# A change to a kernel

A Trainium2 kernel in raw Bass. Each change is traced through the code before it is run; then its result is given, and at the end why.

## The inputs

The reference program's inputs, by name, type and shape:

~~~text
x: float32 [16, 64, 512]
ctx_4096: float32 [16, 64, 512]
pos_BxS2: int32 [16, 64]
mask_BxSxS2_ik0: int32 [16, 64, 64]
L0_xattn_Wq: float32 [64, 64]
L0_xattn_bq: float32 [64]
L0_xattn_Wk: float32 [64, 64]
L0_xattn_bk: float32 [64]
L0_xattn_Wv: float32 [64, 64]
L0_xattn_bv: float32 [64]
L0_xattn_Wo: float32 [64, 64]
L0_xattn_bo: float32 [64]
L0_ffn_gate_w: float32 [512, 8]
L0_ffn_expert_w: float32 [8, 512, 512]
L1_ffn_gate_w: float32 [512, 8]
L1_ffn_up_w: float32 [512, 1024]
L1_ffn_down_w: float32 [1024, 512]
L1_ffn_fc1_w: float32 [512, 256]
L1_ffn_fc2_w: float32 [256, 512]
L1_ffn_expert_w: float32 [256, 256]
L1_ffn_ln_gamma: float32 [512]
L1_ffn_ln_beta: float32 [512]
L2_xattn_Wq: float32 [512, 4096]
L2_xattn_Wk: float32 [512, 1024]
L2_xattn_Wv: float32 [512, 1024]
L2_xattn_Wo: float32 [4096, 512]
L2_ffn_weight: float32 [512, 512]
L2_ffn_bias: float32 [512]
L2_ffn_centroids: float32 [64, 512]
L2_ffn_assignments: int32 [512]
L3_xattn_Wq: float32 [512, 512]
L3_xattn_bq: float32 [512]
L3_xattn_Wk: float32 [512, 512]
L3_xattn_bk: float32 [512]
L3_xattn_Wv: float32 [512, 512]
L3_xattn_bv: float32 [512]
L3_xattn_interference: float32 [16, 4, 4]
L3_xattn_amp: float32 [1]
L3_xattn_Wo: float32 [512, 512]
L3_xattn_bo: float32 [512]
L3_ffn_c1_w: float32 [16, 512]
L3_ffn_c2_w: float32 [1792, 16]
L3_ffn_w1: float32 [1792, 512]
L3_ffn_w2t: float32 [1792, 512]
~~~

## The kernel

This version passes the check below. Parts that the changes do not touch are left out, as marked.

~~~python
from contextlib import ExitStack
import numpy as np
import concourse.bass as bass
from concourse import mybir
F32 = mybir.dt.float32
F32R = mybir.dt.float32r
I32 = mybir.dt.int32
U32 = mybir.dt.uint32
ALU = mybir.AluOpType
ACT = mybir.ActivationFunctionType
AX = mybir.AxisListType.X
P = 128
B, S, D = 16, 64, 512
NT = B * S // P
# ... lines 15 to 19 left out
H0, WIN = 8, 16
HD0 = S // H0
PADL = WIN // 2
KW = D + WIN - 1
# ... lines 24 to 107 left out
X, XT, CT, C, CONST = 0, 4096, 8192, 12288, 16384
# ... lines 109 to 111 left out
R = (SMALL + 1024 + 7) // 8 * 8
# ... lines 113 to 119 left out
    def __init__(self, sem, base=0, total=None):
        self.sem, self.base, self.total = sem, base, total
# ... lines 122 to 124 left out
class Machine:
# ... lines 126 to 130 left out
        self.bank = ctx.enter_context(nc.psum_tensor("banks", [P, 8, 512], F32))
# ... lines 132 to 136 left out
    def sem(self, name, total=None):
        if self.fresh:
            self.fresh -= 1
            s = Sem(self.ctx.enter_context(self.nc.semaphore(name)), 0, total)
        else:
            old = self.spare.pop(0)
            s = Sem(old.sem, old.base + old.total, total)
        if total:
            self.spare.append(s)
        return s
    def buf(self, name, at, words, dtype=F32):
        assert at + words <= WORDS and at % 8 == 0
        return self.nc.alloc_sbuf_tensor_at(name, [P, words], dtype, offset=self.at + 4 * at)
    def use(self, name, words, split=0):
        self.words = words
        self.plain = self.buf(name, R, words)
        self.split = self.buf(name + "_split", R + words, split, F32R) if split else None
    def f(self, at, n, *shape):
        if at < R:
            t = self.A[:, at:at + n]
        elif at < R + self.words:
            t = self.plain[:, at - R:at - R + n]
        else:
            return self.r(at, n, *shape).bitcast(F32)
        return shaped(t, shape)
    def r(self, at, n, *shape):
        at -= R + self.words
        assert at >= 0
        return shaped(self.split[:, at:at + n], shape)
    def const(self, name):
        lo, hi = CONST_AT[name]
        return self.A[:, CONST + lo:CONST + hi]
    def load(self, sp, to, src, sem, part=P):
        sp.dma_start(self.f(to, src.shape[-1])[0:part, :], src).then_inc(sem.sem, 16)
    def own(self, v, ins):
        ins.then_inc(self.vector_self.sem, 1)
        self.vector_own += 1
        v.wait_ge(*self.vector_self(self.vector_own))
    def moments(self, v, norm, t):
        f = self.f
        self.own(v, v.bn_stats(f(STAT + 6 * t, 6), f(X + t * D, D)))
        ins = v.bn_aggr(f(MEAN + 2 * t, 2), f(STAT + 6 * t, 6))
        if t % 4 == 3:
            self.own(v, ins)
            var = f(MEAN + 2 * (t - 3), 8, 4, 2)[:, :, 1]
            v.tensor_scalar(f(RSTD + t - 3, 4), var, EPS, None, ALU.add).then_inc(self.var_done.sem, 1)
    def rsqrt(self, g, norm):
        if norm == 0:
            g.wait_ge(*self.half_set(1))
        for h in range(2):
            self.rsqrt_half(g, norm, h)
    def rsqrt_half(self, g, norm, h):
        f = self.f
        g.wait_ge(*self.var_done(2 * norm + h + 1))
        g.tensor_tensor(f(RSTD + 4 * h, 4), f(RSTD + 4 * h, 4), f(HALVES, 4), ALU.pow).then_inc(self.rstd_done.sem, 1)
    def scale(self, v, norm, xn):
        f = self.f
        for t in range(NT):
            if t % 4 == 0:
                v.wait_ge(*self.rstd_done(2 * norm + t // 4 + 1))
            v.tensor_scalar(f(xn + t * D, D), f(X + t * D, D), f(MEAN + 2 * t, 1), f(RSTD + t, 1), ALU.subtract,
                            ALU.mult).then_inc(self.xn_done.sem, 1)
def mm(pe, dst, lhsT, rhs, k=0, n=1):
    return pe.matmul(dst, lhsT=lhsT, rhs=rhs, start=(k == 0), stop=(k == n - 1))
def mm3(pe, dst, lhsT, rhs, k, n):
    for x, (i, j) in enumerate(((0, 0), (0, 1), (1, 0))):
        s = pe.matmul(dst, lhsT=lhsT[i], rhs=rhs[j], start=(k == 0 and x == 0), stop=(k == n - 1 and x == 2))
    return s
def turn4(m, pe, b, src):
    for c in range(DC):
        s = pe.transpose(m.bank[:, b, c * P:(c + 1) * P], src[:, c * P:(c + 1) * P], m.const("ident"))
    return s
def attn0(m):
    f, r, A, bank, dram = m.f, m.r, m.A, m.bank, m.dram
    Q0, K0, V0 = XT, R, R + NT * KW
    TOP, PROD = V0 + NT * KW, CT
    DOTS = TOP + D
    ATT = DOTS + WIN * D
    SELT = ATT + 2 * WIN * D
    AV, PAIRS, SUM = K0, 4, PROD
    m.use("window", 2 * NT * KW + (1 + WIN) * D, 2 * WIN * D + 2 * P)
    w0_in, x_in, c_in, const_in = (m.sem(n) for n in ("w0_in", "x_in", "c_in", "const_in"))
    pads_set, proj_mm, proj_out = (m.sem(n, k) for n, k in (("pads_set", 4), ("proj_mm", 24), ("proj_out", 24)))
    prod_v, prod_g, dots_mm, dots_out = (
        m.sem(n, k) for n, k in (("prod_v", 80), ("prod_g", 48), ("dots_mm", 128), ("dots_out", 16)))
    top_done, sub_v, sub_g, exp_done = (
        m.sem(n, k) for n, k in (("top_done", 1), ("sub_v", 2), ("sub_g", 2), ("exp_done", 4)))
    sum_done, att_v, att_g, hi_done = (
# ... lines 225 to 231 stand in the diff
    ON_G = (1, 4, 6)
    ON_V = tuple(t for t in range(NT) if t not in ON_G)
    cuts = [slice(c * P, (c + 1) * P) for c in range(4)]
    order = (1, 0, 3, 2)
    scale0 = HD0 ** -0.5
    bias0 = f(W0 + 4 * P, 4)
    dots = f(DOTS, WIN * D, WIN, D)
    hi, lo = r(ATT, WIN * D, WIN, D), r(ATT + WIN * D, WIN * D, WIN, D)
    def over_w(at, cut):
        return f(at, D)[:, cut].unsqueeze(1).broadcast_to([P, WIN, P])
    def sync(sp):
        m.load(sp, W0, dram["w0"], w0_in)
        m.load(sp, X, dram["x"], x_in)
        m.load(sp, C, dram["c"], c_in)
        m.load(sp, CONST, dram["const"], const_in)
    def tensor(pe):
        pe.wait_ge(*w0_in(16))
        pe.wait_ge(*c_in(16))
        for n, (j, t) in enumerate(todo):
            if n >= 8:
                pe.wait_ge(*proj_out(n - 7))
            if j == 0:
                pe.wait_ge(*m.xn_done(t + 1))
            src = XT if j == 0 else C
            mm(pe, bank[:, n % 8, :], f(W0 + j * P, P), f(src + t * D, D)).then_inc(proj_mm.sem, 1)
        pe.wait_ge(*const_in(16))
        pe.wait_ge(*proj_out(24))
        at = CONST + CONST_AT["selw"][0] + P - 16
        for w in range(WIN):
            if w >= 2:
                pe.wait_ge(*dots_out(w - 1))
            for t in range(NT):
                if t in ON_G:
                    pe.wait_ge(*prod_g(w * len(ON_G) + ON_G.index(t) + 1))
                else:
                    pe.wait_ge(*prod_v(w * len(ON_V) + ON_V.index(t) + 1))
                sel = A[:, at - 16 * (t % 2):at - 16 * (t % 2) + 32]
                mm(pe, bank[t // 2 * 32:t // 2 * 32 + 32, w % 2, :], sel, f(PROD + t * D, D), t % 2,
                   2).then_inc(dots_mm.sem, 1)
        pe.wait_ge(*low_v(3))
        pe.wait_ge(*low_g(1))
        def to_out(k):
            t = k // (WIN // 2)
            pe.wait_ge(*pair_done(k + 1))
            if k % (WIN // 2) == 0 and t >= 2:
                pe.wait_ge(*add_done(t - 1))
            mm(pe, bank[:, 4 + t % 2, :], f(W0 + 3 * P, P), f(AV + 2 * (k % PAIRS) * D, D), k % (WIN // 2),
               WIN // 2).then_inc(out_mm.sem, 1)
        for n in range(NT * WIN):
# ... lines 281 to 288 stand in the diff
            s.then_inc(wide_mm.sem, 1)
            if n % 2 and n >= 5:
                to_out((n - 5) // 2)
        to_out(NT * WIN // 2 - 2)
        to_out(NT * WIN // 2 - 1)
    def vector(v):
        v.wait_ge(*x_in(16))
        for t in range(NT):
            m.moments(v, 0, t)
        m.scale(v, 0, XT)
        v.wait_ge(*proj_out(24))
        v.wait_ge(*pads_set(4))
        v.memset(f(TOP, D), -3e38)
        for w in range(WIN):
            for t in ON_V:
                if w:
                    v.wait_ge(*dots_mm(NT * (w - 1) + t + 1))
                v.tensor_tensor(f(PROD + t * D, D), f(Q0 + t * D, D), f(K0 + t * KW + w, D),
                                ALU.mult).then_inc(prod_v.sem, 1)
            if w % 2:
                for u in (w - 2, w - 1):
                    if u >= 0:
                        v.wait_ge(*dots_out(u + 1))
                        m.own(v, v.tensor_tensor(f(TOP, D), f(TOP, D), f(DOTS + u * D, D), ALU.max))
        v.wait_ge(*dots_out(WIN))
        s = v.tensor_tensor(f(TOP, D), f(TOP, D), f(DOTS + (WIN - 1) * D, D), ALU.max)
        s.then_inc(top_done.sem, 1)
        v.wait_ge(*top_done(1))
        for c in (1, 3):
            v.tensor_tensor(dots[:, :, cuts[c]], dots[:, :, cuts[c]], over_w(TOP, cuts[c]),
                            ALU.subtract).then_inc(sub_v.sem, 1)
        for c in order:
            cut = cuts[c]
            v.wait_ge(*exp_done(c + 1))
            m.own(v, v.tensor_reduce(f(SUM, D)[:, cut], dots[:, :, cut].rearrange("p w t -> p t w"), axis=AX, op=ALU.add))
            s = v.reciprocal(f(SUM, D)[:, cut], f(SUM, D)[:, cut])
            s.then_inc(sum_done.sem, 1)
            if c in (1, 2):
                v.wait_ge(*sum_done(order.index(c) + 1))
                v.tensor_tensor(dots[:, :, cut], dots[:, :, cut], over_w(SUM, cut), ALU.mult).then_inc(att_v.sem, 1)
        for n, c in enumerate(order):
            if c != 2:
# ... lines 331 to 344 stand in the diff
        v.wait_ge(*out_mm((t + 1) * WIN // 2))
        x = f(X + t * D, D)
        v.scalar_tensor_tensor(x, bank[:, 4 + t % 2, :], bias0[:, 3:4], x, ALU.add, ALU.add).then_inc(add_done.sem, 1)
    def pool(g):
        g.memset(f(HALVES, NT), -0.5).then_inc(m.half_set.sem, 1)
        for at in (K0, V0):
            kv = f(at, NT * KW, NT, KW)
            g.memset(kv[:, :, 0:PADL], 0.0).then_inc(pads_set.sem, 1)
            g.memset(kv[:, :, PADL + D:KW], 0.0).then_inc(pads_set.sem, 1)
        m.rsqrt(g, 0)
        g.wait_ge(*proj_out(24))
        g.wait_ge(*pads_set(4))
        for w in range(WIN):
            for t in ON_G:
                if w:
                    g.wait_ge(*dots_mm(NT * (w - 1) + t + 1))
                g.tensor_tensor(f(PROD + t * D, D), f(Q0 + t * D, D), f(K0 + t * KW + w, D),
                                ALU.mult).then_inc(prod_g.sem, 1)
        g.wait_ge(*top_done(1))
        for c in (0, 2):
            g.tensor_tensor(dots[:, :, cuts[c]], dots[:, :, cuts[c]], over_w(TOP, cuts[c]),
                            ALU.subtract).then_inc(sub_g.sem, 1)
        for c in (0, 3):
            g.wait_ge(*sum_done(order.index(c) + 1))
            g.tensor_tensor(dots[:, :, cuts[c]], dots[:, :, cuts[c]], over_w(SUM, cuts[c]), ALU.mult).then_inc(att_g.sem, 1)
        g.wait_ge(*hi_done(4))
        g.tensor_tensor(lo[:, :, cuts[2]], dots[:, :, cuts[2]], hi[:, :, cuts[2]].bitcast(F32),
# ... lines 372 to 378 stand in the diff
        for n, (j, t) in enumerate(todo):
            act.wait_ge(*proj_mm(n + 1))
            to = (Q0 + t * D, K0 + t * KW + PADL, V0 + t * KW + PADL)[j]
            act.activation(f(to, D), bank[:, n % 8, :], ACT.Identity, bias=bias0[:, j:j + 1]).then_inc(proj_out.sem, 1)
        for w in range(WIN):
            act.wait_ge(*dots_mm(NT * (w + 1)))
            act.activation(f(DOTS + w * D, D), bank[:, w % 2, :], ACT.Copy).then_inc(dots_out.sem, 1)
        for c, cut in enumerate(cuts):
            if c % 2:
                act.wait_ge(*sub_v(c // 2 + 1))
            else:
                act.wait_ge(*sub_g(c // 2 + 1))
            act.activation(dots[:, :, cut], dots[:, :, cut], ACT.Exp, scale=scale0).then_inc(exp_done.sem, 1)
        for n, c in enumerate(order):
            if c in (1, 2):
                act.wait_ge(*att_v(1 if c == 1 else 2))
            else:
                act.wait_ge(*att_g(1 if c == 0 else 2))
            act.activation(hi[:, :, cuts[c]], dots[:, :, cuts[c]], ACT.Copy).then_inc(hi_done.sem, 1)
        for t in range(NT):
            if t >= 2:
                act.wait_ge(*wide_mm(WIN * (t - 1)))
            at = CONST + CONST_AT["selt"][0] + t * P
            act.activation(r(SELT + t % 2 * P, P), f(at, P), ACT.Copy).then_inc(selt_done.sem, 1)
    m.end = add_done(NT)
    return tensor, vector, scalar, pool, sync
def gate_rows(m, act, mm_sem, mm_at, out_sem, to):
    for h in range(2):
        act.wait_ge(*mm_sem(mm_at + h + 1))
        act.activation(m.f(to + h * HALF, HALF)[0:E0, :], m.bank[0:E0, 4 + h, :], ACT.Copy).then_inc(out_sem.sem, 1)
def gate_turn(m, pe, rows_done, turned, to):
    pe.wait_ge(*rows_done(2))
    for t in range(NT):
        s = pe.transpose(m.bank[:, 7, t * E0:(t + 1) * E0], m.f(to + t * P, P)[0:E0, :], m.const("ident")[0:E0, 0:E0])
    s.then_inc(turned.sem, 1)
def ffn0(m):
    f, r, A, bank, dram = m.f, m.r, m.A, m.bank, m.dram
    LOT = DC * D
    XN, WREP = R, R + 4096
    GATE = R + 4096 + 128
    LOG = GATE + 32
    TOP8, IDX, TMP = LOG + 64, LOG + 128, LOG + 192
    STAGED = R + 6144
    XTS = R + 12288
    EXS = XTS + 8192
    GS = EXS + 4096
    m.use("experts", 12288, 16384)
    gate_in, ct_in = m.sem("gate0_in"), m.sem("ct_in")
    expert_in = [m.sem(f"expert_in{j}") for j in range(3)]
    xlo = m.sem("ffn0_xlo", NT)
    ghi, glo, gate_mm, rows_done, gate_turned = (
        m.sem(f"ffn0_{n}", k) for n, k in (("ghi", 1), ("glo", 1), ("gate_mm", 2), ("rows", 2), ("gturned", 1)))
    gap_done, frac_done, wrep_done = m.sem("ffn0_gap", 1), m.sem("ffn0_frac", 1), m.sem("ffn0_wrep", 1)
    ehi, elo, expert_mm = (m.sem(f"ffn0_{n}", k) for n, k in (("ehi", E0), ("elo", E0), ("expert_mm", E0 * NT)))
    x_done = m.sem("ffn0_x")
    start = m.end
    xs = [r(XTS + x * DC * N, DC * N, DC, N) for x in (0, 1)]
    m.ct_in = ct_in
    def es(e, c):
        return [r(EXS + e % 2 * 2 * LOT + x * LOT + c * D, D) for x in (0, 1)]
    def sync(sp):
        sp.wait_ge(*start)
        m.load(sp, GATE, dram["gate0"], gate_in)
        for e in range(3):
            m.load(sp, STAGED + e * LOT, dram["expert0"][:, e * LOT:(e + 1) * LOT], expert_in[e])
        m.load(sp, CT, dram["ct"], ct_in)
        for e in range(3, E0):
            sp.wait_ge(*elo(e - 2))
            m.load(sp, STAGED + e % 3 * LOT, dram["expert0"][:, e * LOT:(e + 1) * LOT], expert_in[e % 3])
    def tensor(pe):
        pe.wait_ge(*start)
        for t in range(NT):
            pe.wait_ge(*m.xn_done(8 + t + 1))
            if t >= 4:
                pe.wait_ge(*xlo(t - 3))
            turn4(m, pe, t % 4, f(XN + t * D, D)).then_inc(m.turned.sem, 1)
        pe.wait_ge(*xlo(NT))
        pe.wait_ge(*glo(1))
        for h in range(2):
            for c in range(DC):
# ... lines 459 to 553 left out
def attn1(m):
    f, A, bank, dram = m.f, m.A, m.bank, m.dram
# ... lines 556 to 562 left out
    wide_mm, q_done, o_mm, x_done = (m.sem(f"attn1_{n}") for n in ("wide_mm", "q", "o_mm", "x"))
# ... lines 564 to 568 left out
    def tensor(pe):
# ... lines 570 to 589 left out
        def widen(t):
# ... lines 591 to 593 left out
            mm(pe, bank[:, t % 2, :], A[:, at:at + P], f(KE, D)).then_inc(wide_mm.sem, 1)
# ... lines 595 to 603 left out
    def vector(v):
# ... lines 605 to 618 left out
        def query(t):
            v.wait_ge(*wide_mm(t + 1))
# ... lines 621 to 650 left out
    f, bank, dram = m.f, m.bank, m.dram
# ... lines 652 to 782 left out
    f, r, bank, dram, nc = m.f, m.r, m.bank, m.dram, m.nc
# ... lines 784 to 1173 left out
    f, bank, dram = m.f, m.bank, m.dram
# ... lines 1175 to 1280 left out
def attn3(m):
    f, A, bank, dram = m.f, m.A, m.bank, m.dram
# ... lines 1283 to 1312 left out
    def tensor(pe):
# ... lines 1314 to 1330 left out
        def feature_rows(w, src, first):
            for i in range(DC * 2):
                T, h, n = i // 2, i % 2, first + i
# ... lines 1334 to 1443 left out
    def scalar(act):
# ... lines 1445 to 1452 left out
        def feature_rows(w, dst, first, done):
            for i in range(DC * 2):
                T, h, n = i // 2, i % 2, first + i
# ... lines 1456 to 1533 left out
    f, bank, dram = m.f, m.bank, m.dram
# ... lines 1535 to 1822 left out
~~~

## The check

Each version is built for the chip and then run in the instruction-level simulator with its race detector on. The run must end, and the outputs must be finite and agree with the reference within bounds. A version can fail by a data race, a semaphore race, a deadlock, NaN or inf, wrong values, a read of memory that it has not written, or a refusal by the build. The simulator fills memory that was never written with NaN and refuses most reads of bytes that still belong to an earlier tile. The race detector takes semaphore waits and drains, with what follows from them, as order. Queue order serves between TensorE's matmuls and transposes, except in the row-tile case below; on another engine it does not order a compute instruction's write after an earlier compute instruction's read, whatever the distance. It also counts as data races, when nothing orders them, two engines on one PSUM bank and 32-partition quadrant, reads included; two matmuls from different row tiles of one tiling mode into one bank and quadrant; and two Pool instructions in which different Q7 cores both read or both write the same 16 partitions, the cores being counted from each operand's start partition. A wait on an engine's compute instruction covers its earlier compute instructions. Most reads of SBUF or PSUM bytes last written under another tensor's name are refused, padding included.

## Change 1, to the kernel above

~~~diff
--- before.py
+++ after.py
@@ -225,7 +225,7 @@
         m.sem(n, k) for n, k in (("sum_done", 4), ("att_v", 2), ("att_g", 2), ("att_hi", 4)))
     low_v, low_g = m.sem("att_low_v", 3), m.sem("att_low_g", 1)
     selt_done, wide_mm, av_done, pair_done, out_mm = (
-        m.sem(n, k) for n, k in (("selt_done", 8), ("wide_mm", 128), ("av_done", 128), ("pair_done", 64),
+        m.sem(n, k) for n, k in (("selt_done", 8), ("wide_mm", 128), ("av_done", 64), ("pair_done", 64),
                                  ("out0_mm", 64)))
     add_done = m.sem("add0_done")
     todo = [(j, t) for t in range(NT) for j in (1, 2)] + [(0, t) for t in range(NT)]
@@ -281,8 +281,8 @@
             t, w = n // WIN, n % WIN
             if w == 0:
                 pe.wait_ge(*selt_done(t + 1))
-            if n >= 4:
-                pe.wait_ge(*av_done(n - 3))
+            if n >= 4 and n % 2 == 0:
+                pe.wait_ge(*av_done(n // 2 - 1))
             for x in (0, 1):
                 s = pe.matmul(bank[:, n % 4, :], lhsT=r(SELT + t % 2 * P, P), rhs=r(ATT + x * WIN * D + w * D, D),
                               start=x == 0, stop=x == 1)
@@ -331,14 +331,17 @@
                 v.wait_ge(*hi_done(n + 1))
                 v.tensor_tensor(lo[:, :, cuts[c]], dots[:, :, cuts[c]], hi[:, :, cuts[c]].bitcast(F32),
                                 ALU.subtract).then_inc(low_v.sem, 1)
-        for n in range(NT * WIN):
-            t, w, k = n // WIN, n % WIN, n // 2
-            v.wait_ge(*wide_mm(n + 1))
+        for k in range(NT * WIN // 2):
+            n = 2 * k
+            t, w = n // WIN, n % WIN
+            v.wait_ge(*wide_mm(n + 2))
             if k >= PAIRS:
                 v.wait_ge(*out_mm(k - PAIRS + 1))
-            v.tensor_tensor(f(AV + n % (2 * PAIRS) * D, D), bank[:, n % 4, :], f(V0 + t * KW + w, D),
+            first = f(V0 + t * KW + w, D)
+            both = bass.AP(first.tensor, first.offset, [list(first.ap[0]), [1, 2], [1, D]])
+            v.tensor_tensor(f(AV + 2 * (k % PAIRS) * D, 2 * D, 2, D), bank[:, n % 4:n % 4 + 2, :], both,
                             ALU.mult).then_inc(av_done.sem, 1)
-            if w == 5 and t:
+            if w == 6 and t:
                 add(v, t - 1)
         add(v, NT - 1)
     def add(v, t):
@@ -372,7 +375,7 @@
                         ALU.subtract).then_inc(low_g.sem, 1)
         for k in range(NT * WIN // 2):
             at = AV + 2 * (k % PAIRS) * D
-            g.wait_ge(*av_done(2 * k + 2))
+            g.wait_ge(*av_done(k + 1))
             g.tensor_tensor(f(at, D), f(at, D), f(at + D, D), ALU.add).then_inc(pair_done.sem, 1)
     def scalar(act):
         act.wait_ge(*w0_in(16))
~~~

### Trace

1. Hunks in order.
- `av_done` total goes from 128 to 64.
- The tensor loop waits on `av_done` only at even n ≥ 4, at value `n // 2 - 1`. It protects banks 0 to 3.
- The vector loop runs over k = 0..63. Each trip waits `wide_mm(n + 2)`, then one multiply covers banks n%4 and n%4+1, a hand-built operand `both` over V0, and both halves of AV slot k%4. The `add` trigger moves from w == 5 to w == 6.
- Pool waits `av_done(k + 1)` instead of `2 * k + 2`.

2. Semaphore total. `sem` makes a reused semaphore begin at `old.base + old.total`, so the declared total must equal the real increments. The new loop has NT*WIN//2 = 8*16/2 = 64 trips, each with one `.then_inc(av_done.sem, 1)`. The total is 64 and matches. The waiters are PE (largest value 126//2-1 = 62) and Pool (largest 64). No other printed line uses this local name. Only vector increments it. Closed by the count.

3. PE bank reuse. Can a matmul write a bank that vector still reads, now that odd n has no wait?
- n = 0..3 fill banks 0..3 with no wait. Their earlier users are the dots and projection reads. PE has passed `proj_out(24)`, and `low_v(3)` comes from vector after `dots_out(WIN)`.
- n = 4 waits `av_done(1)`, which is k=0, the read of banks 0 and 1. n = 5 writes bank 1, released by that same instruction.
- n = 6 waits `av_done(2)`, k=1, banks 2 and 3. Middle: n = 64 waits 31, k=30, n=60,61, banks 0 and 1. Last: n = 126 waits 62, k=61, n=122,123, banks 2 and 3; n = 127 writes bank 3.

Each odd matmul follows the even one's wait in the PE stream, so it too starts after the release.

4. Vector read of PSUM. `wide_mm(n + 2)`: k=0 waits 2, k=1 waits 4, k=63 waits 128, the exact total. The matmul of n+1 is the second of the pair, and its completion covers n. While vector reads banks 0,1, PE may write banks 2,3 or, in `to_out`, banks 4 and 5. Never the same bank. `n % 4` is 0 or 2, so the slice never runs beyond bank 3.

5. Is a two-bank read legal? The Trainium skill's page Advanced Engine Details and Errata says that trn2 allows one instruction to read several PSUM banks. The one-bank limit is for a matmul output. The input is fp32 at an aligned start. Only `bank` is a PSUM input; `both` and the output are in SBUF, so the rule of at most one PSUM tensor input holds. Each operand has the partition dim and two free dims, [2, 512].

6. The operand `both`. `first` is `plain[:, ...]` with D words, and the new pattern keeps `first.ap[0]` as the partition dim, then `[1, 2]`, `[1, D]`. Element (i, d) is V0 + t*KW + w + i + d, which is what the old code read at w+i. The largest offset is w=14, i=1, d=511: 526 = KW-1 with KW = 8·0+512+16-1 = 527. It stays in tile t's row segment. Later steps are one element, so no partition step is implied. The overlap is between reads only; a source that repeats elements is already in `over_w`, which broadcasts. The tensor name remains `window`.

7. Are those V0 words written? `proj_out(24)` and `pads_set(4)` are waited by vector before the dots loop; act writes the centre and Pool the 8 left and 7 right pads (8+512+7 = 527). Complete coverage.

8. The output. `f(AV + 2 * (k % PAIRS) * D, 2 * D, 2, D)`: AV = K0 = R; slots at 0, 1024, 2048, 3072, end 4096 words, below 8*527 = 4216, so it does not touch V0. It lies in `plain`. Old address n%8*D for n=2k and 2k+1 equals the two halves. The body of `shaped` is left out; the same helper is called elsewhere with two-part shapes such as `WIN, D`.

First writes over K0: vector's own reads finished through prod_v, `dots_mm` and `dots_out(WIN)`; Pool's through prod_g and the same chain.

9. Slot reuse. k=4 waits `out_mm(1)`: matmul 0 has read slot 0, and it waited `pair_done(1)`, so Pool has read both halves. k=63 waits `out_mm(60)`, pair 59, slot 3. Pool's `av_done(k + 1)` covers both halves at once, then its in-place sum increments `pair_done`. `to_out` reads the first half only. Ordered.

10. Deadlock? For a general k, vector needs PE's n=2k+1 and `out_mm(k-3)`, i.e. `to_out(k-4)`, issued after n=2k-3. PE on its way to 2k+1 needs `av_done(k-1)` (vector trip k-2) and, at n=2k-1, `to_out(k-3)`, hence Pool pair k-3 and vector trip k-3. All are strictly earlier trips. First case: n=5 issues `to_out(0)`; k=4 needs `wide_mm(10)` and `out_mm(1)`; n=12 needs `av_done(5)`. It advances.

11. The moved `add`. w takes even values only, so w == 6 is reached once per tile, at k = 8t+3. `add(v, t-1)` waits `out_mm(8t)`, issued by PE at n=16t+3; the same trip k already waited `out_mm(8t)`. PE's next need of it: `to_out(8(t+1))` at n=16t+21 waits `add_done(t)`, which is this add, and no vector trip up to 8t+3 depends on that matmul. At t=1: k=11, `out_mm(8)`, bank 4, while PE fills bank 5. `to_out(16)` at n=37 waits `add_done(1)`. Last: t=7 adds tile 6 at k=59, then `add(v, 7)` waits `out_mm(64)`, given by the final two `to_out` calls. Eight adds, `m.end = add_done(8)` met.

12. SELT reuse: act waits `wide_mm(16*(t-1))`, still incremented once per n. Unaffected.

13. Weighing. No data race, cycle or miscount emerges. The riskiest access is the two-bank read of `bank[:, n % 4:n % 4 + 2, :]`, closed by `v.wait_ge(*wide_mm(n + 2))` before it and `pe.wait_ge(*av_done(n // 2 - 1))` after it. What remains is a small chance that the builder objects to the overlapping pattern. The forecast is a pass.

Verdict before the run: it passes the check (chance of passing: 90 in 100).

### Result

The version passed the check. It also gave the right result on a Trainium2 chip.

## Why change 1 passed

A near version deadlocked:

~~~text
DeadlockException: Deadlock detected!
simulate(): machine quiescent with 55 timeline(s) still parked — deadlock:
  core 0 I-11229: parked on SemWait { wait: SyncWait { sync_type: semaphore, id: 139, ant_name: Some("ffn0_xlo"), wait_mode: sem_ge_imm, wait_value: Some(9), wait_reg: None }, receive_overhead_ns: 29 }
  core 0 I-11249
~~~

From that version to this one:

~~~diff
--- before.py
+++ after.py
@@ -226,5 +226,5 @@
     low_v, low_g = m.sem("att_low_v", 3), m.sem("att_low_g", 1)
     selt_done, wide_mm, av_done, pair_done, out_mm = (
-        m.sem(n, k) for n, k in (("selt_done", 8), ("wide_mm", 128), ("av_done", 128), ("pair_done", 64),
+        m.sem(n, k) for n, k in (("selt_done", 8), ("wide_mm", 128), ("av_done", 64), ("pair_done", 64),
                                  ("out0_mm", 64)))
     add_done = m.sem("add0_done")
~~~

The easiest place to break was the declared total of `av_done`. The new vector loop, `for k in range(NT * WIN // 2)`, increments once per trip: 8*16/2 = 64. A semaphore given a total goes to `self.spare`, and its next user starts at `Sem(old.sem, old.base + old.total, total)`. That arithmetic is the deciding rule, and it comes from the code: the total must equal the increments made. `("av_done", 64)` keeps it.

The near version differs only there, with `("av_done", 128)`. Inside `attn0` nothing would stall, since the largest waits are 62 on PE and 64 on Pool. A later user of that semaphore would start 64 counts too high, so each of its waits would need 64 more increments than it was written for.

The message shows this indirectly. The parked wait is on `ffn0_xlo` for 9. That name has a total of 8, and the printed waits on it go up to 8, so 9 is likely the first count of a later reuse with base 8. This is likely a downstream victim; the user that inherited `av_done` is not named, and the lines that would show it are left out.

Within the loop, `wide_mm(n + 2)` and `av_done(n // 2 - 1)` order both banks of each pair. The version also gave the right result on the chip.

The trace in hindsight. Step 2 decided it: 64 trips, one increment each, against the base that the next user inherits, which is the very count the near version had wrong. Step 8 leaned on the left-out body of `shaped`. The pass settles, for simulator and chip, the doubt in step 13 about the overlapping pattern, along with the two-bank read of step 5.

To carry over. When merging instructions changes how often a semaphore is incremented, and its declared total sets the base for a later user, recount the total as well as the waits: a stale total may stall only a later stage.
